# A change to a kernel

A Trainium2 kernel in raw Bass. Each change is traced through the code before it is run; then its result is given, and at the end why.

## The inputs

From the reference program:

~~~python
kernel_name = 'mk_decoder_postln_d1_seqx_r4_e0d5b6'
~~~

The reference program's inputs, by name, type and shape:

~~~text
x: float32 [2, 1024, 256]
ctx_1024: float32 [2, 77, 256]
mask_BxSxS2_ik1: int32 [2, 1024, 77]
L0_attn_Wq: float32 [256, 256]
L0_attn_Wk: float32 [256, 256]
L0_attn_Wv: float32 [256, 256]
L0_xattn_Wq: float32 [256, 256]
L0_xattn_bq: float32 [256]
L0_xattn_Wk: float32 [256, 256]
L0_xattn_bk: float32 [256]
L0_xattn_Wv: float32 [256, 256]
L0_xattn_bv: float32 [256]
L0_xattn_Wo: float32 [256, 256]
L0_xattn_bo: float32 [256]
L0_ffn_Wg: float32 [256, 8]
L0_ffn_bg: float32 [8]
L0_ffn_W1: float32 [8, 256, 512]
L0_ffn_b1: float32 [8, 512]
L0_ffn_W2: float32 [8, 512, 256]
L0_ffn_b2: float32 [8, 256]
L0_ffn_gamma: float32 [256]
L0_ffn_beta: float32 [256]
~~~

## The kernel

This version passes the check below. Parts that the changes do not touch are left out, as marked.

~~~python
from contextlib import ExitStack
import concourse.bass as bass
from concourse import mybir
ALU = mybir.AluOpType
ACT = mybir.ActivationFunctionType
AX_X = mybir.AxisListType.X
F32 = mybir.dt.float32
BF16 = mybir.dt.bfloat16
I32 = mybir.dt.int32
U32 = mybir.dt.uint32
P = 128
B, S, D = 2, 1024, 256
H, HD = 16, 16
SC = 77
NE, F = 8, 512
NT = B * S // P
C2 = D // P
TG = B * S // 512
GH = 4
# ... lines 20 to 26 left out
EPS = 1e-5
# ... lines 28 to 47 left out
AHEAD0 = 3
Q_BLOCKS = ((0, 0, 3), (48, 0, 2), (80, 0, 1))
# ... lines 50 to 56 stand in the diff
HT = NT // 2
# ... lines 58 to 64 stand in the diff
def build(nc, t):
    with ExitStack() as ctx:
        def sb(name, shape, dt=F32):
            return ctx.enter_context(nc.sbuf_tensor(name, shape, dt))
        def sem(name):
            return ctx.enter_context(nc.semaphore(name))
        bank = [ctx.enter_context(nc.psum_tensor(f"bank{i}", [P, 512], F32)) for i in range(4, 8)]
        quad = ctx.enter_context(nc.psum_tensor("quad", [P, 4, 512], F32))
        bank = [quad[:, i, :] for i in range(4)] + [b[:, :] for b in bank]
        scratch = {w: nc.dram_tensor(f"{w}_parts", (2 * B, 3, HD, 2 * GH * S), BF16, kind="Internal").ap()
# ... lines 75 to 86 stand in the diff
        wqkv = sb("wqkv", [P, 3, C2, D])
        w_in = {n: wqkv[:, i, :, :] for i, n in enumerate(("wq", "wk", "wv"))}
# ... lines 89 to 97 stand in the diff
        ctxT = context.enter_context(nc.sbuf_tensor("ctxT", [P, C2, B * SC], F32))
        k2T = context.enter_context(nc.sbuf_tensor("k2T", [P, 2, B * SC], F32))
        v2 = context.enter_context(nc.sbuf_tensor("v2", [SC, B, D], F32))
# ... lines 101 to 103 left out
        topf = sb("topf", [P, NT, 8])
# ... lines 105 to 110 left out
        rowof = sb("rowof", [P, 2, NT], U32)
        gw = sb("gw", [P, NT, 4])
# ... lines 113 to 124 stand in the diff
        rows = {n: sb(f"{n}_row", [P, D]) for n in ("cbv", "cbo", "gamma", "beta")}
        cbq, cbk = sb("cbq", [P, 2]), sb("cbk", [P, 2])
# ... lines 127 to 132 left out
        def sb1(name, shape, dt=F32):
            return first.enter_context(nc.sbuf_tensor(name, shape, dt))
        xT = sb1("xT", [P, C2, B * S])
        v_all = sb1("v_all", [P, NGRP, KT, GH, VW])
        qstack1, kstack1 = sb1("qstack1", [P, 2, GH, 512], BF16), sb1("kstack1", [P, GH, S], BF16)
        parts = sb1("parts", [P, RING, 3, 512], BF16)
# ... lines 139 to 145 stand in the diff
        probs = sb1("probs", [P, PR, 512])
        outT = sb1("outT", [P, 512])
        rden = sb1("rden", [P, 16])
# ... lines 149 to 168 left out
        inv2 = sb2("inv2", [P, SR, H])
        pT = sb2("pT", [P, 2, VC, 512])
# ... lines 171 to 184 stand in the diff
        qk_ready, hi_done, rest_done, mid_done, parts_done, low_done = map(sem, ("qk_ready", "hi_done", "rest_done", "mid_done", "parts_done", "low_done"))
        parts_stored = [sem(f"parts_stored{i}") for i in range(RING)]
# ... lines 187 to 201 left out
        s2_ready, s2_taken, s2_max, s2_shifted, p2_exp = map(sem, ("s2_ready", "s2_taken", "s2_max", "s2_shifted", "p2_exp"))
        s2_summed, s2_recip, p2_done, p2_turned, pT_done = map(sem, ("s2_summed", "s2_recip", "p2_done", "p2_turned", "pT_done"))
        o2_ready, o2T_done = sem("o2_ready"), sem("o2T_done")
        y2_ready, y2_done = sem("y2_ready"), sem("y2_done")
        x2_done, x2_turned, x2T_done, xrow_done, xlow_done = map(sem, ("x2_done", "x2_turned", "x2T_done", "xrow_done", "xlow_done"))
        logits_ready, gap_done, gap_exp, stat_done, mom_done = map(sem, ("logits_ready", "gap_done", "gap_exp", "stat_done", "mom_done"))
        pool_chain, xb_done = sem("pool_chain"), sem("xb_done")
# ... lines 209 to 214 left out
        zeros_set = sem("zeros_set")
        filled, scattered = [sem(f"filled{h}") for h in range(2)], [sem(f"scattered{h}") for h in range(2)]
        chosen_done, ranks_ready, ranks_taken, row_done, tab_done = map(sem, ("chosen_done", "ranks_ready", "ranks_taken", "row_done", "tab_done"))
        xb_loaded = [sem(f"xb_loaded{i}") for i in range(XB)]
        xb_turned, xbT_done = sem("xb_turned"), sem("xbT_done")
# ... lines 220 to 230 stand in the diff
        LOGITS = [bank[i][:, c:c + 4 * NE] for i, c in ((0, FREE), (0, FREE), (2, 0), (3, 0))]
        RANKS = [bank[3][:, c:c + (HT + 1) * NE].rearrange("p (n e) -> p n e", e=NE) for c in (FREE, 128)]
# ... lines 233 to 240 stand in the diff
        def job_of(u):
            n = EARLY_JOBS - 1 + u
            return n if EARLY_JOBS <= n < QK_JOBS else None
# ... lines 244 to 249 stand in the diff
            def load_input(g):
                sp.dma_start(xT[:, :, g * 512:(g + 1) * 512],
                             t["xT"].rearrange("(c p) n -> p c n", p=P)[:, :, g * 512:(g + 1) * 512]).then_inc(xT_loaded[g], 16)
            for g in range(2):
                load_input(g)
                if g == 0:
                    for i, n in enumerate(("wk", "wv")):
                        sp.dma_start(w_in[n][:, :, :], t[n + "T"].rearrange("(c p) n -> p c n", p=P)).then_inc(w_loaded[i + 1], 16)
                    sp.dma_start(ident[:, :], t["ident"]).then_inc(loaded["const_loaded"], 16)
            def load_late():
# ... lines 260 to 264 left out
                with nc.allow_non_contiguous_dma(reason="the small bias of the experts goes over the partitions"):
                    for dst, src in late:
                        sp.dma_start(dst, src).then_inc(loaded["late_loaded"], 16)
            def store_parts(n):
# ... lines 269 to 271 left out
                for part in range(3):
                    if part == 0:
                        sp.wait_ge(hi_done, n + 1)
                    elif part == 1:
                        sp.wait_ge(mid_done, n + 1)
                    elif n < 4:
                        sp.wait_ge(low_done, n + 1)
                    else:
                        sp.wait_ge(parts_done, n - 3)
                    kept = part if name == "q" else 2 - part
                    dst = scratch[name][b * 2 + half, kept, :, :].rearrange(layout, h=2, s=512)[g % 2]
                    sp.dma_start(dst, parts[:, n % RING, part, :]).then_inc(parts_stored[n % RING], 16)
            def load_group(pair, slot):
                for i in range(RING):
                    sp.wait_ge(parts_stored[i], 48 * (pair + 1))
                for row, part, n in Q_BLOCKS:
                    src = scratch["q"][pair:pair + 1, part:part + n, :, :].rearrange("o r d (h g s) -> g (o r d) h s", h=2, g=2)[slot]
                    sp.dma_start(qstack[slot][row:row + n * HD, :, :, :].rearrange("p h j s -> p h (j s)"), src).then_inc(stack_loaded[slot], 16)
                for row, part, n in K_BLOCKS if pair + slot else ():
                    src = scratch["k"][pair:pair + 1, part:part + n, :, :].rearrange("o r d (g s) -> g (o r d) s", g=2)[slot]
                    sp.dma_start(kstack[slot][row:row + n * HD, :, :].rearrange("p j s -> p (j s)"), src).then_inc(stack_loaded[slot], 16)
            def load_negmax(rows_done, k1):
                slot, half = unit_slot(k1), k1 % 2
                sp.wait_ge(neg_rows, rows_done)
# ... lines 296 to 303 left out
            sp.wait_ge(stack_loaded[0], 16 * LOADS)
# ... lines 305 to 308 left out
            sp.wait_ge(v2_done, 1)
            sp.wait_ge(v2_zeroed, 1)
            for h, s0, n, c, row in V_RUNS:
                sp.dma_start(vbd[row:row + n, :, :, c, h * HD:(h + 1) * HD].rearrange("p b h d -> p (b h) d"),
                             v2[s0:s0 + n, :, :].rearrange("p b (h d) -> p (b h) d", h=2)[:, :, h * HD:(h + 1) * HD]).then_inc(v2_placed, 16)
            def sp_unit(it, k, last):
# ... lines 315 to 319 left out
                if k % 2 == 1 and not last:
                    sp.wait_ge(probs_used, u * STEPS + (STEPS + PR))
# ... lines 322 to 328 left out
            for k in range(2):
                sp.wait_ge(w_stored[k], NE * 16)
            sp.wait_ge(o_normed, UNITS + 1)
            sp.dma_start(w1[:, :, :, :, :].rearrange("p e h c f -> p (e h c f)"), w1d.rearrange("p e n -> p (e n)")).then_inc(w_loaded_all, 16)
            sp.dma_start(w2[:, :, :, :, :].rearrange("p e h c f -> p (e h c f)"), w2d.rearrange("p e n -> p (e n)")).then_inc(w_loaded_all, 16)
            def load_block(m):
                h, i = m // HB, m % HB
                if i == 0:
# ... lines 337 to 348 stand in the diff
                    else:
                        sp.wait_ge(last_done, n - (NT - 4) + 1)
                    sp.dma_start(out_v[:, n, :], acc[:, n, :]).then_inc(out_stored, 16)
            out_v = t["out"].rearrange("(n p) d -> p n d", p=P)
            sp.wait_ge(s2_ready, NT)
            sp.wait_ge(q2_ready, 2 * TG)
            for m in range(LEAD):
# ... lines 356 to 372 stand in the diff
            def project(n, c):
                g, w, half = JOBS[n]
# ... lines 375 to 403 left out
            def project_k2(half):
                if half == 0:
                    pe.wait_ge(v_done, 4)
                    pe.wait_ge(loaded["soon_loaded"], 16 * SOON)
# ... lines 408 to 477 left out
            def turn_x1(g):
                pe.wait_ge(x1_done, g * 4 + 4)
                if g == 0:
                    pe.wait_ge(loaded["late_loaded"], 16 * LATE)
# ... lines 482 to 747 left out
        def _(dve):
# ... lines 749 to 766 left out
            def constant(ins):
                ins.then_inc(constants_set, 1)
# ... lines 769 to 773 left out
            def reduce_max(u, k, p):
                dve.wait_ge(max_ready, u * 16 + p + 1)
                dve.tensor_reduce(rowmax[:, k % 2, p:p + 1], quad[:, 2 * (p % 2):2 * (p % 2) + 2, :].rearrange("p a n -> p (a n)"),
                                  AX_X, ALU.max).then_inc(max_taken, 1)
            def negate(u, k):
                m, hi, low = rowmax[:, k % 2, :], negparts[:, k % 2, 0:16], negparts[:, k % 2, 16:32]
                dve.wait_ge(max_taken, u * 16 + 18)
                dve.tensor_scalar(hi, m, -1.0, None, ALU.mult).then_inc(neg_hi, 1)
                dve.wait_ge(neg_hi, u + 1)
                dve.scalar_tensor_tensor(low, m, -1.0, hi, ALU.mult, ALU.subtract).then_inc(neg_parts, 1)
# ... lines 784 to 786 left out
            for p in range(16):
                reduce_max(0, 0, p)
                if p == 6:
                    dve.wait_ge(cross_ready, 2)
                    dve.tensor_tensor(v2[:, :, :], bank[7][0:SC, :].rearrange("p (b d) -> p b d", b=B),
                                      rows["cbv"][0:SC, :].rearrange("p (o d) -> p o d", o=1).to_broadcast([SC, B, D]), ALU.add).then_inc(v2_done, 1)
# ... lines 793 to 796 left out
            links = [0]
            def mark(ins):
                ins.then_inc(chain, 1)
                links[0] += 1
                return links[0]
            def link(ins):
                dve.wait_ge(chain, mark(ins))
            roots = [0]
            MEAN, VAR, RSTD, T0, T1, ROOT = range(6)
            def start_moments(lo, hi):
                row = [lnv[:, i, lo:hi] for i in range(8)]
                me, ve, mo, vo = (stats[:, lo:hi, i] for i in (1, 2, 4, 5))
                dve.tensor_tensor(row[T1], ve, vo, ALU.add).then_inc(chain, 1)
                dve.tensor_tensor(row[MEAN], me, mo, ALU.add).then_inc(chain, 1)
                links[0] += 2
                link(dve.tensor_tensor(row[T0], me, mo, ALU.subtract))
                dve.tensor_scalar(row[MEAN], row[MEAN], 0.5, None, ALU.mult).then_inc(chain, 1)
                dve.tensor_tensor(row[T0], row[T0], row[T0], ALU.mult).then_inc(chain, 1)
                links[0] += 2
                link(dve.tensor_scalar(row[T1], row[T1], 1.0 / D, EPS, ALU.mult, ALU.add))
                dve.scalar_tensor_tensor(row[VAR], row[T0], 0.25, row[T1], ALU.mult, ALU.add).then_inc(root_wanted, 1)
            def root_moments(lo, hi):
                row = [lnv[:, i, lo:hi] for i in range(8)]
                roots[0] += 1
                dve.wait_ge(root_done, roots[0])
                link(dve.tensor_tensor(row[T0], row[ROOT], row[ROOT], ALU.mult))
                link(dve.scalar_tensor_tensor(row[T0], row[T0], -0.5, row[VAR], ALU.mult, ALU.mult))
                link(dve.scalar_tensor_tensor(row[RSTD], row[T0], 1.5, row[ROOT], ALU.add, ALU.mult))
            def moments(lo, hi):
                start_moments(lo, hi)
                root_moments(lo, hi)
# ... lines 828 to 842 left out
            def norm_x1(g):
# ... lines 844 to 846 left out
                for i in range(4):
                    n = g * 4 + i
                    dve.tensor_scalar(x1[:, i, :], xres[:, n, :], lnv[:, MEAN, n:n + 1], lnv[:, RSTD, n:n + 1],
                                      ALU.subtract, ALU.mult).then_inc(x1_done, 1)
            def take(n):
                dve.wait_ge(s2_ready, n + 1)
# ... lines 853 to 859 left out
                dve.tensor_reduce(max2[:, n % SR, :], sc2[:, n % SR, :, :], AX_X, ALU.max).then_inc(s2_max, 1)
            def sum_probs(n):
                dve.wait_ge(p2_exp, n + 1)
                dve.tensor_reduce(sum2[:, n % SR, :], sc2[:, n % SR, :, :], AX_X, ALU.add).then_inc(s2_summed, 1)
                dve.wait_ge(s2_summed, n + 1)
                dve.reciprocal(inv2[:, n % SR, :], sum2[:, n % SR, :]).then_inc(s2_recip, 1)
            def residual2(g):
                dve.wait_ge(x1b_done, 4 * g + 4)
                for i in range(5):
                    n = 4 * g + i
                    if i < 4:
                        dve.wait_ge(y2_ready, (n | 1) + 1)
                        dve.tensor_tensor(xres[:, n, :], bank[6 + i // 2][:, (i % 2) * D:(i % 2 + 1) * D], xres[:, n, :], ALU.add).then_inc(y2_done, 1)
# ... lines 873 to 876 left out
            def norm_x2(g):
                for n in range(4 * g, 4 * g + 4):
                    dve.tensor_scalar(xres[:, n, :], xres[:, n, :], lnv[:, MEAN, n:n + 1], lnv[:, RSTD, n:n + 1],
                                      ALU.subtract, ALU.mult).then_inc(x2_done, 1)
            def top_two(g):
                tiles = slice(4 * g, 4 * g + 4)
                dve.wait_ge(logits_ready, g + 1)
                dve.tensor_tensor(logits[:, tiles, :], LOGITS[g].rearrange("p (n e) -> p n e", e=NE),
                                  bg[:, :].rearrange("p (o e) -> p o e", o=1).to_broadcast([P, 4, NE]), ALU.add).then_inc(logits_taken, 1)
# ... lines 886 to 892 left out
                link(dve.tensor_copy(topf[:, tiles, :], topi[:, tiles, :]))
                for j in range(2):
                    pk = dve.tensor_tensor(pick[:, j, tiles, :], iota[:, 0:NE].rearrange("p (o e) -> p o e", o=1).to_broadcast([P, 4, NE]),
# ... lines 896 to 901 stand in the diff
                total = ranked[:, HT, :]
                dve.wait_ge(ranks_ready, 2 * h + 2)
# ... lines 904 to 913 left out
                for j in range(2):
                    ml = dve.tensor_tensor(spots[:, j, :, :], pick[:, j, tiles, :], spot[:, :, :], ALU.mult)
                link(ml)
                link(dve.tensor_reduce(rowf[:, :, tiles], spots[:, :, :, :], AX_X, ALU.add))
# ... lines 918 to 925 stand in the diff
                dve.wait_ge(gap_exp, h + 1)
                link(dve.tensor_scalar(gw[:, tiles, 3], gw[:, tiles, 1], 1.0, None, ALU.add))
                link(dve.reciprocal(gw[:, tiles, 2], gw[:, tiles, 3]))
                link(dve.tensor_tensor(gw[:, tiles, 3], gw[:, tiles, 1], gw[:, tiles, 2], ALU.mult))
            def low_x2(g):
# ... lines 931 to 936 stand in the diff
                    dve.wait_ge(y_ready, m - 1)
                dve.tensor_copy(hh[:, m % 2, :, :], hid[:, m % 2, :, :]).then_inc(hh_done, 1)
                dve.wait_ge(hh_done, m + 1)
                dve.tensor_tensor(hl[:, m % 2, :, :], hid[:, m % 2, :, :], hh[:, m % 2, :, :], ALU.subtract).then_inc(hl_done, 1)
            def keep_y(m):
# ... lines 942 to 946 left out
                if m >= YB:
                    dve.wait_ge(ys_stored[m % YB], 16 * (m // YB))
                dve.tensor_tensor(ysb[:, m % YB, :], bank[Y_BANK[m % 2]][:, 0:D],
                                  b2[:, bass.ds(e, 1), :].rearrange("p o d -> p (o d)"), ALU.add).then_inc(y_done, 1)
# ... lines 951 to 964 stand in the diff
                dve.reciprocal(rden[:, :].rearrange("p (q j) -> p q j", q=4), sums[:, :, :, HD]).then_inc(o_recip, 1)
                dve.wait_ge(o_recip, u + 1)
                inv = rden[:, :].rearrange("p (q j o) -> p q j o", q=4, o=1).to_broadcast([P, 4, GH, HD])
                dst = attn[:, u // 4, u % 4, :, :].rearrange("p q (j d) -> p q j d", d=HD)
                dve.tensor_tensor(dst, sums[:, :, :, 0:HD], inv, ALU.mult).then_inc(o_normed, 1)
            def unit(it, k, last):
# ... lines 971 to 1001 left out
                if last and k == 2:
                    dve.wait_ge(loaded["late_loaded"], 16 * LATE)
# ... lines 1004 to 1046 left out
                    low_x2(g - 1)
            top_two(TG - 2)
# ... lines 1049 to 1080 stand in the diff
                if m == 0:
                    root_moments(NT - 4, NT)
                    norm_x2(TG - 1)
# ... lines 1084 to 1090 left out
                elif m == 7:
                    weigh(1)
# ... lines 1093 to 1105 stand in the diff
            def high(n):
                act.wait_ge(qk_ready, n + 1)
# ... lines 1108 to 1110 left out
            def keep_values(m):
                act.wait_ge(v_ready, m + 1)
                g, pair = m // 2, m % 2
                for i in range(2):
                    tile = 4 * g + 2 * pair + i
                    b, kt = tile // KT, tile % KT
                    cp = act.activation(v_all[:, b * NG:(b + 1) * NG, kt, :, 0:HD],
                                        bank[V_BANK[m]][:, i * D:(i + 1) * D].rearrange("p (g j d) -> p g j d", g=NG, d=HD), ACT.Copy)
# ... lines 1119 to 1125 stand in the diff
            soon += [(rows[n][:, :], t[n].rearrange("(o n) -> o n", o=1).to_broadcast([P, D])) for n in ("cbv", "cbo", "gamma", "beta")]
            assert len(soon) == SOON
            with nc.allow_non_contiguous_dma(reason="small bias vectors go over the partitions"):
                for dst, src in soon:
                    act.dma_start(dst, src).then_inc(loaded["soon_loaded"], 16)
# ... lines 1131 to 1134 left out
            for m in range(4):
                high(4 + m)
                keep_values(m)
                if m == 1:
                    for i in range(RING):
                        act.wait_ge(parts_stored[i], 48)
                    for row, part, n in K_BLOCKS:
                        src = scratch["k"][0:1, part:part + n, :, :].rearrange("o r d (g s) -> g (o r d) s", g=2)[0]
                        act.dma_start(kstack[0][row:row + n * HD, :, :].rearrange("p j s -> p (j s)"), src).then_inc(stack_loaded[0], 16)
# ... lines 1144 to 1157 left out
            def keep_turned(n):
                g, i = n // 4, n % 4
                if i == 0 and g:
                    act.wait_ge(o2_ready, 2 * g)
# ... lines 1162 to 1176 left out
            def keep_q2(g):
                for half in range(2):
                    act.wait_ge(q2_ready, g * 2 + half + 1)
                    if g:
                        act.wait_ge(s2_ready, g * 4)
                    act.activation(q2T[:, half, :], bank[Q2_BANK[g] + half], ACT.Identity, bias=cbq[:, half:half + 1]).then_inc(q2_done, 1)
            def keep_o2(g):
                for half in range(2):
                    act.wait_ge(o2_ready, g * 2 + half + 1)
# ... lines 1186 to 1195 left out
            def keep_high(g):
                for n in range(4 * g, 4 * g + 4):
                    act.activation(xrow[:, n, 0:D], xres[:, n, :], ACT.Copy).then_inc(xrow_done, 1)
            def keep_last(c):
                if c == 0:
                    act.wait_ge(logits_ready, TG - 1)
                act.wait_ge(x2_turned, 2 * (TG - 1) + c + 1)
# ... lines 1203 to 1246 left out
            def keep_block(m):
                act.wait_ge(xb_turned, m + 1)
                if m >= 3:
                    act.wait_ge(h_ready, m - 2)
                act.activation(xbT[:, m % 3, :, :], bank[4 + m % 2].bitcast(BF16)[:, 0:4 * P].rearrange("p (c q) -> p c q", q=P), ACT.Copy).then_inc(xbT_done, 1)
            def relu(m):
                h, i = m // HB, m % HB
                act.wait_ge(tab_done, h + 1)
# ... lines 1255 to 1257 left out
                act.wait_ge(h_ready, m + 1)
                for fc in range(FC):
                    act.activation(hid[:, m % 2, fc, :], bank[m % 3][:, fc * P:(fc + 1) * P], ACT.Relu, bias=b1[:, bass.ds(e, 1), fc]).then_inc(hid_done, 1)
            def exp_gap(h):
# ... lines 1262 to 1268 stand in the diff
            keep_block(0)
            keep_block(1)
            exp_gap(0)
            keep_block(2)
            for m in range(BLOCKS):
# ... lines 1274 to 1278 left out
                elif m == 6:
                    exp_gap(1)
# ... lines 1281 to 1286 stand in the diff
            pool.memset(v_all[:, :, :, :, HD:HD + 1], 1.0).then_inc(v_zeroed, 1)
            pool.wait_ge(v_zeroed, 1)
            pool.memset(v_all[:, :, :, :, HD + 1:VW], 0.0).then_inc(v_zeroed, 1)
            pool.wait_ge(v_zeroed, 2)
# ... lines 1291 to 1297 stand in the diff
            pool.wait_ge(probs_ready, 2)
            pool.memset(credit[:, 2:3], 0.0).then_inc(probs_used, PR)
            pool.wait_ge(probs_used, PR)
            pool.wait_ge(loaded["const_loaded"], 16)
# ... lines 1302 to 1307 left out
            for n in range(4):
                pool.wait_ge(mid_done, n + 1)
                pool.tensor_tensor(parts[:, n % RING, 2, :], rest[:, n % 2, :], parts[:, n % RING, 1, :], ALU.subtract).then_inc(low_done, 1)
            count = [0]
            def step(ins):
                ins.then_inc(mask_step, 1)
# ... lines 1314 to 1320 left out
            pool.wait_ge(loaded["late_loaded"], 16 * LATE)
# ... lines 1322 to 1325 left out
            for b in range(B):
                for half in range(2):
                    step(pool.tensor_tensor(kbd[:, b, half, :, :],
                                            k2T[:, half, b * SC:(b + 1) * SC].rearrange("p (o s) -> p o s", o=1).to_broadcast([P, 8, SC]),
                                            block8[:, :].rearrange("p (h o) -> p h o", o=1).to_broadcast([P, 8, SC]), ALU.mult))
# ... lines 1331 to 1338 stand in the diff
                raw, two, src, dst = WEIGHTS[k]
                pool.dma_start(raw[:, :].rearrange("p (c f) -> p c f", c=src.shape[2]), src[e]).then_inc(w_fetched[k], 16)
            def split_weights(e, k):
                raw, two, src, dst = WEIGHTS[k]
# ... lines 1343 to 1348 left out
                pool.tensor_tensor(two[:, 1, :], raw[:, :], two[:, 0, :], ALU.subtract).then_inc(w_split, 1)
                pool.wait_ge(w_split, 2 * m + 2)
                pool.dma_start(dst[:, e, :], two[:, :, :].rearrange("p h n -> p (h n)")).then_inc(w_stored[k], 16)
            pool.wait_ge(v_done, V_JOBS)
            pool.wait_ge(qk_ready, QK_JOBS)
            pool.wait_ge(zeros_set, 1)
            for k in range(2):
                fetch_weights(0, k)
            for e in range(NE):
                fill_sorted(e // FILLS, e % FILLS)
                for k in range(2):
# ... lines 1360 to 1362 left out
            for h in range(2):
                pool.wait_ge(filled[h], 16 * FILLS)
            def root(k, lo, hi):
                pool.wait_ge(root_wanted, k)
                pool.tensor_tensor(lnv[:, 5, lo:hi], lnv[:, 1, lo:hi], power[:, lo:hi], ALU.pow).then_inc(root_done, 1)
# ... lines 1368 to 1382 stand in the diff
                pool.wait_ge(s2_max, n + 1)
                sc = sc2[:, n % SR, :, :]
                pool.tensor_tensor(sc, sc, over_heads(max2[:, n % SR, :]), ALU.subtract).then_inc(s2_shifted, 1)
            def divide(n):
                pool.wait_ge(s2_recip, n + 1)
                sc = sc2[:, n % SR, :, :]
                pool.tensor_tensor(sc, sc, over_heads(inv2[:, n % SR, :]), ALU.mult).then_inc(p2_done, 1)
# ... lines 1390 to 1397 left out
            for n in range(NT):
# ... lines 1399 to 1404 left out
                if n == 3:
                    root(2, KT, NT)
                if n in NORM2:
                    j = NORM2.index(n)
# ... lines 1409 to 1477 stand in the diff
    from concourse.bass_utils import run_bass_kernel_spmd as run
    x = np.ascontiguousarray(inputs["x"]).reshape(B * S, D)
    def a(name):
        return np.ascontiguousarray(inputs[name])
    arrays = {
# ... lines 1483 to 1488 left out
        "wqT": np.ascontiguousarray(np.asarray(inputs["L0_attn_Wq"]).T),
        "wkT": np.ascontiguousarray(np.asarray(inputs["L0_attn_Wk"]).T),
        "wvT": np.ascontiguousarray(np.asarray(inputs["L0_attn_Wv"]).T),
# ... lines 1492 to 1497 stand in the diff
    t = {n: nc.dram_tensor(f"in_{n}", a.shape, mybir.dt.from_np(a.dtype), kind="ExternalInput").ap() for n, a in arrays.items()}
    t["out"] = nc.dram_tensor("out_y", (B * S, D), F32, kind="ExternalOutput").ap()
# ... lines 1500 to 1502 left out
~~~

## The check

Each version is built for the chip and then run in the instruction-level simulator with its race detector on. The run must end, and the outputs must be finite and agree with the reference within bounds. A version can fail by a data race, a semaphore race, a deadlock, NaN or inf, wrong values, a read of memory that it has not written, or a refusal by the build. The simulator fills memory that was never written with NaN and refuses most reads of bytes that still belong to an earlier tile.

## Change 1, to the kernel above

~~~diff
--- before.py
+++ after.py
@@ -50,7 +50,7 @@
 K_BLOCKS = ((0, 0, 3), (48, 1, 2), (80, 2, 1))
 EC = 17
 MASK_STEPS = 9
-SOON = 13
+SOON = 14
 LATE = 6
 LOADS = len(Q_BLOCKS) + len(K_BLOCKS)
 FC = F // P
@@ -58,7 +58,8 @@
 HB = (2 * S + NE * (P - 1)) // P
 XROWS = HB * P
 FILLS = 4
-XB, YB = 8, 3
+XB, YB = 8, 6
+XW = D + 2
 RING = 4
 LEAD = 6
 FREE = 320
@@ -75,12 +76,13 @@
                    for w in "qk"}
         w1d = nc.dram_tensor("w1_split", (P, NE, 2 * C2 * F), BF16, kind="Internal").ap()
         w2d = nc.dram_tensor("w2_split", (P, NE, 2 * FC * D), BF16, kind="Internal").ap()
-        xs = [nc.dram_tensor(f"x_sorted{h}", (XROWS, 2 * D), BF16, kind="Internal").ap() for h in range(2)]
-        ys = [nc.dram_tensor(f"y_sorted{h}", (HB * P, D), F32, kind="Internal").ap() for h in range(2)]
+        xs = [nc.dram_tensor(f"x_sorted{h}", (XROWS, XW), F32, kind="Internal").ap() for h in range(2)]
+        ys = [nc.dram_tensor(f"y_tokens{h}", (2 * S, D), F32, kind="Internal").ap() for h in range(2)]
         ident = sb("ident", [P, P])
         ident16 = sb("ident16", [P, P], BF16)
         block8 = sb("block8", [P, 8])
         iota = sb("iota", [P, HB])
+        slots = sb("slots", [P, NT])
         before = sb("before", [P, P])
         before16 = sb("before16", [P, P], BF16)
         ones16 = sb("ones16", [P, P], BF16)
@@ -89,9 +91,12 @@
         w_in.update({n: sb(n, [P, C2, D]) for n in ("cwq", "cwk", "cwv", "cwo")})
         x2T = wqkv[:, 0:2, :, :].rearrange("p a c d -> p (a c d)").rearrange("p (c q) -> p c q", c=C2)
         xres = sb("xres", [P, NT, D])
-        attn = sb("attn", [P, 4, 4, 4, GH * HD])
-        acc = attn[:, :, :, :, :].rearrange("p a k q c -> p (a k q c)").rearrange("p (n d) -> p n d", d=D)
-        xrow = attn[:, :, :, :, :].rearrange("p a k q c -> p (a k q c)").bitcast(BF16).rearrange("p (n d) -> p n d", d=2 * D)
+        attn_all = sb("attn_all", [P, NT * XW])
+        attn = attn_all[:, 0:NT * D].rearrange("p (a k q c) -> p a k q c", a=4, k=4, q=4)
+        acc = attn_all[:, 0:NT * D].rearrange("p (n d) -> p n d", d=D)
+        xsend = attn_all[:, :].rearrange("p (n d) -> p n d", d=XW)
+        xrow = attn_all[:, :].bitcast(BF16).rearrange("p (n d) -> p n d", d=2 * XW)
+        tag = xsend[:, :, D:XW]
         stats = sb("stats", [P, NT, 6])
         lnv = sb("lnv", [P, 8, NT])
         context = ctx.enter_context(ExitStack())
@@ -113,12 +118,15 @@
         fill = sb("fill", [P, NE, 8])
         blocks = sb("blocks", [P, 3, NE])
         past = sb("past", [P, HB, NE - 1])
-        table = sb("table", [P, HB])
+        table = sb("table", [P, 2, HB])
+        dest = sb("dest", [P, XB], U32)
         tab = sb("tab", [P, 2, HB], I32)
         efull = sb("efull", [P, NE])
         upto = sb("upto", [P, NE, NE])
         kbd = sb("kbd", [P, B, 2, 8, SC])
         vbd = sb("vbd", [P, B, 2, VC, P])
+        xbeta = [kbd[:, :, :, :, :].rearrange("p b h e s -> p (b h e s)"), vbd[:, :, :, :, :].rearrange("p b h c q -> p (b h c q)")]
+        xbeta = [v[:, 0:HT * D].rearrange("p (n d) -> p n d", d=D) for v in xbeta]
         cap = sb("cap", [P, NT, SC])
         maski = cap[:, :, :].bitcast(I32)
         power = sb("power", [P, NT])
@@ -139,7 +147,7 @@
         rest = sb1("rest", [P, 2, 512])
         qstack = [sb1("qstack0", [P, 2, GH, 512], BF16), qstack1]
         kstack = [sb1("kstack0", [P, GH, S], BF16), kstack1]
-        zeros = sb1("zeros", [P, 512])
+        blank = sb1("blank", [P, XW])
         negrows = sb1("negrows", [32, 2, P], BF16)
         rowmax = sb1("rowmax", [P, 2, 16])
         negparts = sb1("negparts", [P, 2, 32], BF16)
@@ -171,14 +179,16 @@
         o2T = sb2("o2T", [P, 2, 512])
         logits = sb2("logits", [P, NT, NE])
         second.close()
-        xb = sb("xb", [P, XB, 2 * D], BF16)
+        xb32 = sb("xb", [P, XB, XW])
+        xb = xb32[:, :, :].bitcast(BF16)
+        xtag = xb32[:, :, D:XW]
         xbT = sb("xbT", [P, 3, 4, P], BF16)
         hid = sb("hid", [P, 2, FC, P])
         hh = sb("hh", [P, 2, FC, P], BF16)
         hl = sb("hl", [P, 2, FC, P], BF16)
         ysb = sb("ysb", [P, YB, D])
+        b2 = sb("b2", [P, NE, D])
         yg = sb("yg", [P, HT, 2, D])
-        b2 = sb("b2", [P, NE, D])
         loaded = {n: sem(n) for n in ("const_loaded", "soon_loaded", "late_loaded")}
         w_loaded = [sem(f"w_loaded{i}") for i in range(3)]
         xT_loaded = [sem(f"xT_loaded{i}") for i in range(TG)]
@@ -220,11 +230,11 @@
         h_ready, hid_done, hh_done, hl_done = map(sem, ("h_ready", "hid_done", "hh_done", "hl_done"))
         y_ready, y_done = sem("y_ready"), sem("y_done")
         ys_stored = [sem(f"ys_stored{i}") for i in range(YB)]
-        yg_loaded = [sem(f"yg_loaded{i}") for i in range(HT)]
-        mixed = sem("mixed")
+        yg_loaded = [sem(f"yg_loaded{i}") for i in range(HT // 2)]
+        dest_done = sem("dest_done")
+        mixed, normed = sem("mixed"), sem("normed")
         block = ctx.enter_context(nc.Block())
         ORDER = [(0, 0), (1, 0), (0, 1), (1, 1), (0, 2), (0, 3), (1, 2), (1, 3)]
-        MOMENTS = [o for o in ORDER if o[1] < TG - 1]
         X1_BANK, Q2_BANK = [0, 6, 6, 6], [2, 6, 6, 6]
         DIVIDED = ((1,), (1, 2), (), (1,))
         START2 = (2, 3, 5)
@@ -233,8 +243,9 @@
         Y_BANK = (6, 7)
         NORM2 = (5, 8, 12)
         BLOCKS = 2 * HB
-        MIX, FIRST, LAST, SHOWN = (HB + 10, HB + 18), (HB + 14, HB + 21), (HB + 18, HB + 22), (HB + 20, None)
-        SPREAD1, SPREAD0 = [5 + 7 * j // 8 for j in range(2 * HT)], [HB + 1 + j for j in range(2 * HT)]
+        MIX, FIRST, LAST = (HB + 6, HB + 12), (HB + 9, HB + 15), (HB + 12, HB + 18)
+        FETCHED = HB + 9
+        SPREAD1 = [5 + j // 2 if j < HT else 1 + j for j in range(2 * HT)]
         JOBS = [(g, w, half) for b in range(B) for half in range(2) for g in (2 * b, 2 * b + 1) for w in (0, 1)]
         QK_JOBS, V_JOBS, EARLY_JOBS = 4 * TG, 2 * TG, 8
         QK_BANK = [(4, 5, 0, 1)[n % 4] if n < EARLY_JOBS else 7 for n in range(QK_JOBS)]
@@ -244,6 +255,12 @@
         V_BANK = [6 + m % 2 for m in range(V_JOBS)]
         def unit_slot(k):
             return (k // 2) % 2
+        def await_outputs(eng, h):
+            for i in range(YB):
+                eng.wait_ge(ys_stored[i], 16 * len(range(i, (h + 1) * HB, YB)))
+        def load_outputs(eng, h, i):
+            src = ys[h][4 * P * i:4 * P * (i + 1), :].rearrange("(n p j) d -> p n (j d)", n=2, j=2)
+            eng.dma_start(yg[:, 2 * i:2 * i + 2, :, :].rearrange("p n j d -> p n (j d)"), src).then_inc(yg_loaded[i], 16)
         @block.sync
         def _(sp):
             sp.dma_start(w_in["wq"][:, :, :], t["wqT"].rearrange("(c p) n -> p c n", p=P)).then_inc(w_loaded[0], 16)
@@ -337,12 +354,9 @@
                     sp.wait_ge(scattered[h], 16 * 2 * HT)
                 if m >= XB:
                     sp.wait_ge(xb_turned, m - XB + 1)
-                sp.dma_start(xb[:, m % XB, :], xs[h][i * P:(i + 1) * P, :]).then_inc(xb_loaded[m % XB], 16)
-            def store_block(m):
-                h, i = m // HB, m % HB
-                sp.wait_ge(y_done, m + 1)
-                sp.dma_start(ys[h][i * P:(i + 1) * P, :], ysb[:, m % YB, :]).then_inc(ys_stored[m % YB], 16)
-            def store_tiles(g, k):
+                    sp.wait_ge(dest_done, m - XB + 1)
+                sp.dma_start(xb32[:, m % XB, :], xs[h][i * P:(i + 1) * P, :]).then_inc(xb_loaded[m % XB], 16)
+            def store_tiles(g):
                 for n in range(4 * g, 4 * g + 4):
                     if g < TG - 1:
                         sp.wait_ge(out_done, n + 1)
@@ -356,17 +370,20 @@
                 load_block(m)
             sp.wait_ge(o2_ready, 2 * TG)
             sp.dma_start(b2[:, :, :].rearrange("p e d -> p (e d)"), t["b2"].rearrange("(o e) d -> o (e d)", o=1).to_broadcast([P, NE * D])).then_inc(b2_loaded, 16)
-            start = {b: max(b - LEAD, HB - 5 + (b - HB) // 2 if b >= HB else 0) for b in range(LEAD, BLOCKS)}
-            for m in range(BLOCKS):
-                for b in range(LEAD, BLOCKS):
-                    if start[b] == m:
-                        load_block(b)
-                store_block(m)
-                if m == SHOWN[0]:
-                    store_tiles(0, m)
-            store_tiles(1, 0)
-            store_tiles(2, 0)
-            store_tiles(3, 0)
+            for m in range(LEAD, BLOCKS):
+                load_block(m)
+                if m == FETCHED:
+                    await_outputs(sp, 0)
+                    for i in range(HT // 2):
+                        load_outputs(sp, 0, i)
+            store_tiles(0)
+            store_tiles(1)
+            await_outputs(sp, 1)
+            sp.wait_ge(mixed, 2)
+            for i in range(0, HT // 2, 2):
+                load_outputs(sp, 1, i)
+            store_tiles(2)
+            store_tiles(3)
             sp.wait_ge(out_stored, 16 * NT)
         @block.tensor
         def _(pe):
@@ -896,6 +913,8 @@
                                            topf[:, tiles, j:j + 1].to_broadcast([P, 4, NE]), ALU.is_equal)
                 link(pk)
                 dve.tensor_tensor(chosen[:, tiles, :], pick[:, 0, tiles, :], pick[:, 1, tiles, :], ALU.add).then_inc(chosen_done, 1)
+                dve.tensor_copy(tag[:, tiles, 0], slots[:, tiles])
+                dve.tensor_copy(tag[:, tiles, 1], topf[:, tiles, 0])
             def place(h):
                 tiles = slice(HT * h, HT * h + HT)
                 count, ends, starts = (blocks[:, i, :] for i in range(3))
@@ -918,8 +937,8 @@
                 dve.tensor_copy(rowof[:, :, tiles], rowf[:, :, tiles]).then_inc(row_done, 1)
                 link(dve.tensor_tensor(past[:, :, :], ends[:, 0:NE - 1].rearrange("p (o e) -> p o e", o=1).to_broadcast([P, HB, NE - 1]),
                                        iota[:, 0:HB].rearrange("p (i o) -> p i o", o=1).to_broadcast([P, HB, NE - 1]), ALU.is_le))
-                link(dve.tensor_reduce(table[:, :], past[:, :, :], AX_X, ALU.add))
-                dve.tensor_copy(tab[:, h, :], table[:, :]).then_inc(tab_done, 1)
+                link(dve.tensor_reduce(table[:, h, :], past[:, :, :], AX_X, ALU.add))
+                dve.tensor_copy(tab[:, h, :], table[:, h, :]).then_inc(tab_done, 1)
                 dve.tensor_tensor(gw[:, tiles, 0], top[:, tiles, 1], top[:, tiles, 0], ALU.subtract).then_inc(gap_done, 1)
             def weigh(h):
                 tiles = slice(HT * h, HT * h + HT)
@@ -931,6 +950,11 @@
                 for n in range(4 * g, 4 * g + 4):
                     dve.wait_ge(xrow_done, n + 1)
                     dve.tensor_tensor(xrow[:, n, D:2 * D], xres[:, n, :], xrow[:, n, 0:D], ALU.subtract).then_inc(xlow_done, 1)
+            def send_rows(m):
+                h, i, r = m // HB, m % HB, m % XB
+                dve.wait_ge(xb_loaded[r], 16 * (m // XB) + 16)
+                dve.scalar_tensor_tensor(dest[:, r:r + 1], xtag[:, r, 1:2], table[:, h, i:i + 1], xtag[:, r, 0:1],
+                                         ALU.not_equal, ALU.add).then_inc(dest_done, 1)
             def split_hidden(m):
                 dve.wait_ge(hid_done, FC * m + FC)
                 if m >= 2:
@@ -951,14 +975,12 @@
             def mix(g):
                 h = g // 2
                 for n in range(4 * g, 4 * g + 4):
-                    dve.wait_ge(yg_loaded[n % HT], 32 * h + 32)
+                    dve.wait_ge(yg_loaded[n % HT // 2], 16 * h + 16)
                     ins = dve.scalar_tensor_tensor(acc[:, n, :], yg[:, n % HT, 0, :], gw[:, n, 2:3], xres[:, n, :], ALU.mult, ALU.add)
                 link(ins)
                 for n in range(4 * g, 4 * g + 4):
                     ins = dve.scalar_tensor_tensor(acc[:, n, :], yg[:, n % HT, 1, :], gw[:, n, 3:4], acc[:, n, :], ALU.mult, ALU.add)
                 ins.then_inc(mixed, 1)
-                dve.wait_ge(mixed, g + 1)
-                group_stats(g)
             def normalise(u):
                 sums = bank[7].rearrange("p (q j c) -> p q j c", q=4, c=VW)
                 dve.wait_ge(o_turned, u + 2)
@@ -1049,32 +1071,33 @@
             bn = residual2(TG - 1)
             link(bn)
             start_moments(NT - 4, NT)
-            def group_stats(g):
+            def group_stats(k, g):
+                dve.wait_ge(mixed if k == 0 else normed, g + 1)
                 for n in range(4 * g, 4 * g + 4):
                     dve.bn_stats(stats[:, n, :], acc[:, n, :]).then_inc(stat_done, 1)
-            def await_moments(k, g):
-                if g < TG - 1:
-                    dve.wait_ge(mom_done, MOMENTS.index((k, g)) + 1)
-                else:
-                    dve.wait_ge(stat_done, 4 * ORDER.index((k, g)) + 4)
-                    moments(4 * g, 4 * g + 4)
+                dve.wait_ge(stat_done, 4 * ORDER.index((k, g)) + 4)
+                start_moments(4 * g, 4 * g + 4)
             def first_norm(g):
-                await_moments(0, g)
+                root_moments(4 * g, 4 * g + 4)
                 dve.wait_ge(xb_done, g + 1)
                 tiles = range(4 * g, 4 * g + 4)
                 for n in tiles:
                     ins = dve.scalar_tensor_tensor(acc[:, n, :], acc[:, n, :], lnv[:, MEAN, n:n + 1], rows["gamma"][:, :], ALU.subtract, ALU.mult)
                 link(ins)
                 for n in tiles:
-                    ins = dve.scalar_tensor_tensor(acc[:, n, :], acc[:, n, :], lnv[:, RSTD, n:n + 1], xres[:, n, :], ALU.mult, ALU.add)
-                link(ins)
-                group_stats(g)
+                    ins = dve.scalar_tensor_tensor(acc[:, n, :], acc[:, n, :], lnv[:, RSTD, n:n + 1], xbeta[n // HT][:, n % HT, :], ALU.mult, ALU.add)
+                ins.then_inc(normed, 1)
+            def last_moments(g):
+                lo, hi = 4 * g, 4 * g + 4
+                root_moments(lo, hi)
+                dve.scalar_tensor_tensor(lnv[:, 6, lo:hi], lnv[:, MEAN, lo:hi], -1.0, lnv[:, RSTD, lo:hi], ALU.mult, ALU.mult).then_inc(mom_done, 1)
             def last_norm(g):
-                await_moments(1, g)
+                root_moments(4 * g, 4 * g + 4)
                 for n in range(4 * g, 4 * g + 4):
                     dve.tensor_scalar(acc[:, n, :], acc[:, n, :], lnv[:, MEAN, n:n + 1], lnv[:, RSTD, n:n + 1],
                                       ALU.subtract, ALU.mult).then_inc(last_done, 1)
             for m in range(BLOCKS):
+                send_rows(m)
                 split_hidden(m)
                 if m:
                     keep_y(m - 1)
@@ -1093,13 +1116,22 @@
                 for g in range(2):
                     if m == MIX[g]:
                         mix(g)
+                    if m == MIX[g] + 1:
+                        group_stats(0, g)
                     if m == FIRST[g]:
                         first_norm(g)
+                    if m == FIRST[g] + 1:
+                        group_stats(1, g)
+                    if m == LAST[g]:
+                        last_moments(g)
             keep_y(BLOCKS - 1)
             for g in (2, 3):
                 mix(g)
+                group_stats(0, g)
             for g in (2, 3):
                 first_norm(g)
+                group_stats(1, g)
+            last_moments(2)
             last_norm(TG - 1)
         @block.scalar
         def _(act):
@@ -1119,7 +1151,7 @@
                 cp.then_inc(v_done, 1)
             soon = [(w_in[n][:, :, :], t[n].rearrange("(c p) n -> p c n", p=P)) for n in ("cwk", "cwv")]
             soon += [(ctxT[:, :, :], t["ctxT"].rearrange("(c p) n -> p c n", p=P)),
-                     (block8[:, :], t["block8"]), (iota[:, :], t["iota"]),
+                     (block8[:, :], t["block8"]), (iota[:, :], t["iota"]), (slots[:, :], t["slots"]),
                      (cbq[:, :], t["cbq"].rearrange("(h p) -> p h", p=P)), (cbk[:, :], t["cbk"].rearrange("(h p) -> p h", p=P)),
                      (wg[:, :, :], t["wg"].rearrange("(c p) n -> p c n", p=P)),
                      (bg[:, :], t["bg"].rearrange("(o n) -> o n", o=1).to_broadcast([P, NE]))]
@@ -1262,7 +1294,7 @@
                 act.wait_ge(gap_done, h + 1)
                 act.activation(gw[:, HT * h:HT * h + HT, 1], gw[:, HT * h:HT * h + HT, 0], ACT.Exp).then_inc(gap_exp, 1)
             def finish_tiles(g):
-                act.wait_ge(mom_done, MOMENTS.index((1, g)) + 1)
+                act.wait_ge(mom_done, g + 1)
                 for n in range(4 * g, 4 * g + 4):
                     act.activation(acc[:, n, :], acc[:, n, :], ACT.Identity, bias=lnv[:, 6, n:n + 1], scale=lnv[:, 2, n:n + 1]).then_inc(out_done, 1)
             keep_o2(TG - 1)
@@ -1281,6 +1313,10 @@
                 for g in range(2):
                     if m == LAST[g]:
                         finish_tiles(g)
+            await_outputs(act, 1)
+            act.wait_ge(mixed, 2)
+            for i in range(1, HT // 2, 2):
+                load_outputs(act, 1, i)
             finish_tiles(2)
         @block.gpsimd
         def _(pool):
@@ -1291,7 +1327,8 @@
             for i in range(2):
                 pool.memset(kstack[i][MAXROW:P, :, :], 1.0).then_inc(ones_set, 1)
                 pool.wait_ge(ones_set, i + 1)
-            pool.memset(zeros[:, :], 0.0).then_inc(zeros_set, 1)
+            pool.memset(blank[:, 0:D], 0.0)
+            pool.memset(blank[:, D:XW], 2.0 * S).then_inc(zeros_set, 1)
             pool.memset(credit[:, 0:1], 0.0).then_inc(max_taken, 2)
             pool.wait_ge(max_taken, 2)
             pool.memset(credit[:, 1:2], 0.0).then_inc(probs_ready, 2)
@@ -1331,8 +1368,8 @@
             assert count[0] == MASK_STEPS
             def fill_sorted(h, i):
                 lo, hi = i * HB // FILLS, (i + 1) * HB // FILLS
-                pool.dma_start(xs[h].rearrange("(p r) c -> p r c", p=P)[:, lo:hi, :],
-                               zeros[:, :].bitcast(BF16)[:, 0:2 * D].rearrange("p (o c) -> p o c", o=1).to_broadcast([P, hi - lo, 2 * D])).then_inc(filled[h], 16)
+                pool.dma_start(xs[h].rearrange("(r p) c -> p r c", p=P)[:, lo:hi, :],
+                               blank[:, :].rearrange("p (o c) -> p o c", o=1).to_broadcast([P, hi - lo, XW])).then_inc(filled[h], 16)
             WEIGHTS = ((w1raw, w1two, t["w1"].rearrange("e (c p) f -> e p c f", p=P), w1d),
                        (w2raw, w2two, t["w2"].rearrange("e (c p) f -> e p c f", p=P), w2d))
             def fetch_weights(e, k):
@@ -1368,15 +1405,11 @@
             def add_bias2(n):
                 pool.wait_ge(x1_done, n // 4 * 4 + 4)
                 pool.tensor_tensor(xres[:, n, :], x1[:, n % 4, :], rows["cbo"][:, :], ALU.add).then_inc(x1b_done, 1)
-            def scatter(tiles, after=None):
-                h = tiles[0] // HT
+            def scatter(n, j):
+                h = n // HT
                 pool.wait_ge(row_done, h + 1)
-                for n in tiles:
-                    pool.wait_ge(xlow_done, n + 1)
-                    for j in range(2):
-                        if after:
-                            pool.wait_ge(y_done, after[2 * (n - HT) + j])
-                        pool.indirect_dma_start(xs[h], bass.IndirectOffsetOnAxis(ap=rowof[:, j, n:n + 1], axis=0), xrow[:, n, :], None).then_inc(scattered[h], 16)
+                pool.wait_ge(xlow_done, n + 1)
+                pool.indirect_dma_start(xs[h], bass.IndirectOffsetOnAxis(ap=rowof[:, j, n:n + 1], axis=0), xsend[:, n, :], None).then_inc(scattered[h], 16)
             def over_heads(v):
                 return v.rearrange("p (h o) -> p h o", o=1).to_broadcast([P, H, SC])
             def shift(n):
@@ -1409,69 +1442,36 @@
                     root(3 + j, 4 * j, 4 * j + 4)
                 if n + 4 < NT:
                     add_bias2(n + 4)
-                if n == NT - 4:
-                    scatter(range(0, 4))
-                elif n == NT - 3:
-                    scatter(range(4, HT))
-            def gather(h, tiles):
-                for i in range(YB):
-                    pool.wait_ge(ys_stored[i], 16 * len(range(i, (h + 1) * HB, YB)))
-                for i in tiles:
-                    n = HT * h + i
-                    if h and i % 4 == 0:
-                        pool.wait_ge(mixed, i // 4 + 1)
-                    for j in range(2):
-                        if h == 0:
-                            pool.wait_ge(y_done, SPREAD0[2 * i + j])
-                        pool.indirect_dma_start(yg[:, i, j, :], None, ys[h], bass.IndirectOffsetOnAxis(ap=rowof[:, j, n:n + 1], axis=0)).then_inc(yg_loaded[i], 16)
+                if n in (NT - 4, NT - 3):
+                    for i in range(4 * (n - (NT - 4)), 4 * (n - (NT - 4)) + 4):
+                        for j in range(2):
+                            scatter(i, j)
+            def send_block(m):
+                h = m // HB
+                pool.wait_ge(y_done, m + 1)
+                pool.indirect_dma_start(ys[h], bass.IndirectOffsetOnAxis(ap=dest[:, m % XB:m % XB + 1], axis=0), ysb[:, m % YB, :], None, bounds_check=2 * S - 1, oob_is_err=False).then_inc(ys_stored[m % YB], 16)
             def add_beta(g):
-                pool.wait_ge(mixed, g + 1)
-                pool.tensor_tensor(xres[:, 4 * g:4 * g + 4, :], xres[:, 4 * g:4 * g + 4, :],
+                pool.wait_ge(x2_done, 4 * g + 4)
+                pool.wait_ge(s2_ready, NT)
+                pool.wait_ge(o2_ready, 2 * TG)
+                own = slice(4 * (g % 2), 4 * (g % 2) + 4)
+                pool.tensor_tensor(xbeta[g // 2][:, own, :], xres[:, 4 * g:4 * g + 4, :],
                                    rows["beta"][:, :].rearrange("p (o d) -> p o d", o=1).to_broadcast([P, 4, D]), ALU.add).then_inc(xb_done, 1)
             root(6, NT - 4, NT)
-            scatter(range(HT, NT), SPREAD1)
-            gather(0, range(0, 6))
-            links = [0]
-            def link(ins):
-                ins.then_inc(pool_chain, 1)
-                links[0] += 1
-                pool.wait_ge(pool_chain, links[0])
-            def moments(k, g):
-                lo, hi = 4 * g, 4 * g + 4
-                mean, var, rstd, a, b, root_ = (lnv[:, i, lo:hi] for i in range(6))
-                me, ve, mo, vo = (stats[:, lo:hi, i] for i in (1, 2, 4, 5))
-                pool.wait_ge(stat_done, 4 * ORDER.index((k, g)) + 4)
-                link(pool.tensor_tensor(mean, me, mo, ALU.add))
-                link(pool.tensor_tensor(a, me, mo, ALU.subtract))
-                link(pool.tensor_tensor(b, ve, vo, ALU.add))
-                link(pool.tensor_scalar(mean, mean, 0.5, None, ALU.mult))
-                link(pool.tensor_tensor(a, a, a, ALU.mult))
-                link(pool.tensor_scalar(b, b, 1.0 / D, EPS, ALU.mult, ALU.add))
-                link(pool.tensor_scalar(a, a, 0.25, None, ALU.mult))
-                link(pool.tensor_tensor(var, a, b, ALU.add))
-                link(pool.tensor_tensor(root_, var, power[:, lo:hi], ALU.pow))
-                link(pool.tensor_tensor(a, root_, root_, ALU.mult))
-                link(pool.tensor_tensor(a, a, var, ALU.mult))
-                link(pool.tensor_scalar(a, a, -0.5, 1.5, ALU.mult, ALU.add))
-                rs = pool.tensor_tensor(rstd, a, root_, ALU.mult)
-                if k == 0:
-                    rs.then_inc(mom_done, 1)
-                else:
-                    link(rs)
-                    link(pool.tensor_tensor(a, mean, rstd, ALU.mult))
-                    pool.tensor_scalar(lnv[:, 6, lo:hi], a, -1.0, None, ALU.mult).then_inc(mom_done, 1)
-            for k, g in MOMENTS:
-                if (k, g) == (1, 0):
-                    gather(0, range(6, HT))
-                if (k, g) == (0, 2):
-                    gather(1, range(HT))
-                if (k, g) == (1, TG - 2):
-                    root(7, NT - 4, NT)
-                    add_beta(3)
-                moments(k, g)
-                if k == 0:
-                    add_beta(g)
-            root(8, NT - 4, NT)
+            for m in range(BLOCKS):
+                send_block(m)
+                for j, at in enumerate(SPREAD1):
+                    if at == m:
+                        pool.wait_ge(h_ready, m + 4)
+                        scatter(HT + j // 2, j % 2)
+                if m in (HB - 3, HB - 1, HB + 1, HB + 3):
+                    add_beta((m - (HB - 3)) // 2)
+                for g in range(2):
+                    for k, at in enumerate((MIX, FIRST)):
+                        if m == at[g] + 1:
+                            root(7 + ORDER.index((k, g)), 4 * g, 4 * g + 4)
+            for k, g in ORDER[4:]:
+                root(7 + ORDER.index((k, g)), 4 * g, 4 * g + 4)
 def kernel(**inputs):
     import numpy as np
     import concourse.bacc as bacc
@@ -1492,6 +1492,7 @@
         "ident": np.eye(P, dtype=np.float32),
         "block8": np.repeat(np.eye(8, dtype=np.float32), HD, axis=0),
         "iota": np.tile(np.arange(HB, dtype=np.float32), (P, 1)),
+        "slots": np.arange(NT * P, dtype=np.float32).reshape(NT, P).T % S * 2,
         "before": np.triu(np.ones((P, P), np.float32), 1),
     }
     nc = bacc.Bacc("TRN2", target_bir_lowering=False, num_devices=1)
~~~

### Trace

1. Hunks in order.
   - Constants: `SOON` 14, `YB` 6, `XW = D + 2` = 258.
   - DRAM: `xs` becomes F32 `(XROWS, XW)`; `ys` becomes `(2 * S, D)` in token order.
   - SBUF: `slots`, `attn_all` with views `attn`, `acc`, `xsend`, `xrow`, `tag`; `table` gets a half index; `dest`; `xbeta` over `kbd`/`vbd`; `blank` for `zeros`; `xb32`; `b2` moved before `yg`.
   - Semaphores: four `yg_loaded`, plus `dest_done` and `normed`.
   - Schedules: `MIX`, `FIRST`, `LAST`, `FETCHED`, `SPREAD1`.
   - SP: block stores go; plain loads of `yg` come in. ACT loads half of the second set.
   - DVE: tag copies, `send_rows`, all moments.
   - GpSimd: fill layout, `send_block`, `add_beta`, roots.
   - Host: `slots`.

2. Counts. `HB` = 3064 // 128 = 23, `BLOCKS` = 46, `XROWS` = 2944, `HT` = 8. The `soon` list is 2 + 8 + 4 = 14, equal to `SOON`.

3. Aliasing in `attn_all`. `xsend` row n starts at float 258n. Its bf16 view has 516 columns: high parts at 0:256, low parts at 256:512, and `tag` at floats 256:258. They are disjoint. `acc` tile n covers floats 256n to 256n+255. Could `mix(1)` hit a half-1 row that is still being scattered? It ends at float 2047 and `xsend` row 8 starts at 2064. `mix(2)` enters row 7's tail and rows 8 up, but SP waits `scattered[1]` before `load_block(23)`, and DVE later waits for that load. Closed.

4. Who writes the tags before the scatter? `top_two` copies `slots` and the linked `topf` with no increment. `scatter` waits `row_done`, attached to a later DVE instruction in `place`. The Trainium skill's PSUM page gives VectorE a strict FIFO queue and says engine-attached updates fire on completion, and the unincremented first `pick` of each pair relies on the same thing. The full `soon_loaded` wait on DVE stands in lines left out.

5. Blank rows. The fill writes 5, 6, 6, 6 blocks of 128 rows (bounds 0, 5, 11, 17, 23), so all 2944 rows. Two memsets share one increment on the second; each Q7 core takes its shares in order, so all cores finishing the second have finished the first. The tag is 2048, 2048. `dest` = (2048 != expert) + 2048 = 2049, above `bounds_check` 2047 with `oob_is_err=False`, so the row is dropped.

6. Real rows. `slots` = (token % 1024) · 2, and `table[:, h, i]` is the block's expert. If it equals the first choice, the comparison gives 0, otherwise 1. Each half's 2048 rows are each hit exactly once. The load views 512 rows as `(n p j)` with n=2, p=128, j=2, which is row 256·tile + 2p + j. That matches the slots and `yg[:, 2i:2i+2]`. Are any `ys` rows left unwritten? Every token has two distinct choices, so none.

7. Reuse of `dest` (8 slots). Can `send_rows(m)` overwrite an offset that `send_block(m-8)` still reads? The DVE order is `send_rows(m)`, `split_hidden(m)`, `keep_y(m-1)`. Before `send_rows(m)` stands `keep_y(m-2)`, which waits `ys_stored[(m-2)%6] >= 16*((m-2)//6)`, that is, completion of send m-8. For m=8, `keep_y(6)` waits 16 on slot 0, which is send 0. It closes exactly. `y_done` m+1 comes from `keep_y(m)`, after `send_rows(m)`, so GpSimd reads a finished offset.

8. Reuse of `xb32`. `load_block(m)` waits `xb_turned` and `dest_done` of m-8. `xb_loaded[r]` therefore cannot run ahead of a waiter.

9. `await_outputs(·, 0)` asks for 4, 4, 4, 4, 4, 3 stores. Each slot has one store in flight because `keep_y` waits the previous one, so a count cannot be met by a mixture of partial increments. For half 1 it asks for every store.

10. Deadlock around the loads. DVE at m=29 runs `mix(0)` and waits `yg_loaded`. SP issues it after `load_block(32)`, which needs `dest_done` 25 and `xb_turned` 25; DVE has passed 30. `load_block(23)` needs 16 half-1 scatters; the last is at GpSimd m=16, needing `y_done` 17 and `h_ready` 20, so blocks through 19, all loaded without `scattered[1]`. While GpSimd waits for `row_done` 2 at m=5, `keep_y` may go on to block 11, and `weigh(1)` at m=7 comes after `place(1)`. No cycle.

11. Roots. DVE starts: m=30 (0,0), 33 (1,0), 36 (0,1), 39 (1,1), then (0,2), (0,3), (1,2), (1,3). This is `ORDER`, and `root_wanted` goes 7 to 14. GpSimd issues roots 7, 8, 9, 10 at m=30, 33, 36, 39, after `y_done` 31, 34, 37, 40, produced at DVE m=31, 34, 37, 40. DVE needs them at 32, 35, 38, 41. The tail takes 11 and 12 in `first_norm(2)` and `first_norm(3)`, then 13 and 14. `stat_done` agrees.

12. `mom_done` is now 1, 2, 3 from `last_moments(0..2)`; `finish_tiles(g)` waits g+1. `MEAN` and `RSTD` are chained before the read. ACT blocks at m=35 for DVE's m=35; its own `relu(35)` is presumably earlier in the left-out lines, and DVE needs nothing later than that block for `last_moments(0)`.

13. `xbeta` needs 2048 floats: `kbd` has 2·2·8·77 = 2464; `vbd` has 512·VC, enough for VC ≥ 4, and 8·77 = 616 rows need five chunks. Is PE still reading them? `add_beta` waits `s2_ready` 16 and `o2_ready` 8, the last score and output matmuls. `xres` is no longer changed; `x2_done` orders its read, and `first_norm` waits `xb_done`. Closed.

14. Second use of `yg`. SP takes pairs 0 and 2, ACT 1 and 3, both after `mixed` 2 and all stores. `yg_loaded` reaches 32, which `mix(2)` and `mix(3)` ask for. SP's earlier `store_tiles(0)` and `(1)` need only `out_done` 8, from inside the loop.

15. Memory reuse. After `second.close()` the order is `xb` 8256 B, `xbT` 3072, `hid` 4096, `hh` and `hl` 4096, `ysb` 6144, so `b2` starts at about 25.7 KB instead of 38.9 KB. Could it cover `o2T` or `logits`, still live after `o2_ready` 8? Those are last in the second region, behind `pT` (20480 B if VC = 5), `sc2` and others. `b2` ends near 33.9 KB, probably within `sc2` or `pT`, which are used up by then. The full list is left out, so a small doubt remains. The first region shrinks by 1016 B against about 0.3 KB of common growth; the full space total cannot be formed.

16. Operands. `send_rows` has `[P,1]` fp32 inputs and scalar, all from partition 0, and a U32 output of small exact integers. GpSimd touches only SBUF and DRAM. The offset column is U32 like `rowof`.

17. Weighing. No fault is found. The riskiest new access is the write of `dest` under outstanding indirect stores, closed by the `ys_stored` wait in `keep_y(m-2)`. Residual risk lies in the unseen layout under `b2` and in how the detector treats several scatters in flight to one `ys`; scatters to `xs` already overlap that way. The forecast is a pass.

Verdict before the run: it passes the check (chance of passing: 77 in 100).

### Result

The version passed the check. It also gave the right result on a Trainium2 chip.

## Why change 1 passed

A near version failed with a data race:

~~~text
RaceCondition: Single-core race (core 0)
WRITE(y_tokens0) without proper synchronization with prior op WRITE(y_tokens0) that updates ys_stored2 to 16, but this WRITE only waited on ys_stored2 >= 0. Both are SDMA packets (numbered per (queue, engine) ring, over the whole run, in the order their producers registered them): prior is packet #58 on SWDGE queue 0 (qPoolDynamic) engine 6; current is packet #59 on SWDGE queue 0 (qPoolDynamic) engine 6: same ring (engine 6), but no packet from #58 up to (not including) #59 carries DMB or WB, and a bit on the later packet itself orders nothing before it. Remedy: DMB or WB on the earlier packet [cut]
[cut]
~~~

From that version to this one (the hunks that bear on the fault; 2 others are left out):

~~~diff
--- before.py
+++ after.py
@@ -78,5 +78,5 @@
         w2d = nc.dram_tensor("w2_split", (P, NE, 2 * FC * D), BF16, kind="Internal").ap()
         xs = [nc.dram_tensor(f"x_sorted{h}", (XROWS, XW), F32, kind="Internal").ap() for h in range(2)]
-        ys = [nc.dram_tensor(f"y_tokens{h}", (2 * S + 2 * P, D), F32, kind="Internal").ap() for h in range(2)]
+        ys = [nc.dram_tensor(f"y_tokens{h}", (2 * S, D), F32, kind="Internal").ap() for h in range(2)]
         ident = sb("ident", [P, P])
         ident16 = sb("ident16", [P, P], BF16)
@@ -1152,5 +1152,5 @@
             soon = [(w_in[n][:, :, :], t[n].rearrange("(c p) n -> p c n", p=P)) for n in ("cwk", "cwv")]
             soon += [(ctxT[:, :, :], t["ctxT"].rearrange("(c p) n -> p c n", p=P)),
-                     (block8[:, :], t["block8"]), (iota[:, :], t["iota"]), (slots[:, :], t["slots"]), (blank[:, D:XW], t["spare"]),
+                     (block8[:, :], t["block8"]), (iota[:, :], t["iota"]), (slots[:, :], t["slots"]),
                      (cbq[:, :], t["cbq"].rearrange("(h p) -> p h", p=P)), (cbk[:, :], t["cbk"].rearrange("(h p) -> p h", p=P)),
                      (wg[:, :, :], t["wg"].rearrange("(c p) n -> p c n", p=P)),
@@ -1328,5 +1328,6 @@
                 pool.memset(kstack[i][MAXROW:P, :, :], 1.0).then_inc(ones_set, 1)
                 pool.wait_ge(ones_set, i + 1)
-            pool.memset(blank[:, 0:D], 0.0).then_inc(zeros_set, 1)
+            pool.memset(blank[:, 0:D], 0.0)
+            pool.memset(blank[:, D:XW], 2.0 * S).then_inc(zeros_set, 1)
             pool.memset(credit[:, 0:1], 0.0).then_inc(max_taken, 2)
             pool.wait_ge(max_taken, 2)
@@ -1450,5 +1450,5 @@
                 h = m // HB
                 pool.wait_ge(y_done, m + 1)
-                pool.indirect_dma_start(ys[h], bass.IndirectOffsetOnAxis(ap=dest[:, m % XB:m % XB + 1], axis=0), ysb[:, m % YB, :], None).then_inc(ys_stored[m % YB], 16)
+                pool.indirect_dma_start(ys[h], bass.IndirectOffsetOnAxis(ap=dest[:, m % XB:m % XB + 1], axis=0), ysb[:, m % YB, :], None, bounds_check=2 * S - 1, oob_is_err=False).then_inc(ys_stored[m % YB], 16)
             def add_beta(g):
                 pool.wait_ge(x2_done, 4 * g + 4)
@@ -1494,5 +1494,4 @@
         "iota": np.tile(np.arange(HB, dtype=np.float32), (P, 1)),
         "slots": np.arange(NT * P, dtype=np.float32).reshape(NT, P).T % S * 2,
-        "spare": np.stack([2 * S + 2 * np.arange(P, dtype=np.float32), np.zeros(P, np.float32)], 1),
         "before": np.triu(np.ones((P, P), np.float32), 1),
     }
~~~

Each half makes 23 indirect stores into one `ys[h]`, several in flight at once, so they must name disjoint rows. Real rows do: `slots` plus the choice bit from `send_rows` gives each of the 2048 token slots once. Blank padding rows are where this could break. They are tagged 2048 and 2048 by `pool.memset(blank[:, D:XW], 2.0 * S)`, so `dest` is 2048 + 1 = 2049, and `bounds_check=2 * S - 1, oob_is_err=False` drops them.

The near version stored them instead. Its `spare` gave partition p the base 2S + 2p and tag 0, so `dest` was 2S + 2p in a block of expert 0 and 2S + 2p + 1 elsewhere. Rows of one store stayed distinct, but blanks in the same partition of two blocks, neither of them of expert 0, hit the same extra row of the `2 * S + 2 * P` table.

The only nearby wait, `ys_stored[m % YB]` in `keep_y`, covers the store six blocks back. The message names `y_tokens0`: the prior write raises `ys_stored2` to 16, which is block 2's store, and the later one waited for 0. The later write is likely a block soon after with a blank in the same partition. The message supplies the rule that two queued writes to the same bytes need a wait between them; the Trainium skill's DMA page agrees that sharing a ring is no such order.

The trace in hindsight. The forecast was right. Steps 5 and 6 decided it: blanks compute to 2049, above 2047, and the real rows fill 0 to 2047 once each. Step 7 closes the eight-slot `dest`: `keep_y(6)` waits for 16 on slot 0, which is store 0. Step 12 rested on left-out `relu` code, step 13 on an unseen `VC`, step 15 on an unseen region list, and step 4 partly on an unseen wait. The result settles both doubts of step 17: the layout under `b2` raises no fault, and several disjoint scatters in flight to one `ys` are accepted. The trace did not say that dropping the blanks is also what keeps concurrent stores from meeting.

To carry over. When sorted rows are scattered to token order with several indirect stores in flight, compute the destination of the padding rows too, across blocks and not only within one store. They must be dropped by the bounds check or be distinct from those of every store not yet waited for.
